# A change to a kernel

A Trainium2 kernel in raw Bass. Each change is traced through the code before it is run; then its result is given, and at the end why.

## The inputs

From the reference program:

~~~python
kernel_name = 'mk_vit_tower_d1_tok_img768_r4_e442e7'
~~~

The reference program's inputs, by name, type and shape:

~~~text
x: float32 [64, 3, 224, 224]
L0_tok_W: float32 [192, 768]
L0_tok_b: float32 [192]
L0_attn_qkv_w: float32 [576, 192]
L0_attn_qkv_b: float32 [576]
L0_attn_ln_g: float32 [192]
L0_attn_ln_b: float32 [192]
L0_ffn_W1: float32 [8, 768, 192]
L0_ffn_b1: float32 [8, 768]
L0_ffn_W2: float32 [8, 192, 768]
L0_ffn_b2: float32 [8, 192]
L0_ffn_Wr1: float32 [192, 192]
L0_ffn_br1: float32 [192]
L0_ffn_Wr2: float32 [8, 192]
L0_ffn_br2: float32 [8]
~~~

## The kernel

This version passes the check below. Parts that the changes do not touch are left out, as marked.

~~~python
from contextlib import ExitStack
import concourse.bass as bass
from concourse import mybir
F32 = mybir.dt.float32
F16 = mybir.dt.float16
BF16 = mybir.dt.bfloat16
U32 = mybir.dt.uint32
I32 = mybir.dt.int32
U16 = mybir.dt.uint16
ALU = mybir.AluOpType
ACT = mybir.ActivationFunctionType
AX = mybir.AxisListType
P = 128
IMAGES = 64
TOKENS = 196
DIM = 192
HI = DIM - P
# ... lines 18 to 20 left out
HEAD_DIM = 16
# ... lines 22 to 46 left out
EXPERTS = 8
HIDDEN = 768
FCH = HIDDEN // P
GT = 256
# ... lines 51 to 58 stand in the diff
XROW = 2 * DIM
TAIL = 8
ROW = XROW + 16
PART = HIDDEN // 2
PCHUNKS = FCH // 2
W1_COLS = 5 * PART
W2_COLS = PCHUNKS * DIM
# ... lines 66 to 77 stand in the diff
SPARE_TILES = SPARE_GROUPS * GTILES
HOT = 3
GATE_BLOCKS = 3
def wait(eng, sem, value):
    if not isinstance(value, int) or value > 0:
        eng.wait_ge(sem, value)
# ... lines 84 to 94 left out
        self.before = body + (k // STEPS) // 2
# ... lines 96 to 101 left out
        self.before = body + k // 2
class Router:
    def __init__(self, nc, ctx):
        def sb(name, shape, dt=F32):
            return ctx.enter_context(nc.sbuf_tensor(name, shape, dt))
        self.wr1 = sb("wr1", [P, 5, 2 * P], F16)
# ... lines 108 to 114 left out
        self.before = sb("before", [P, P], BF16)
# ... lines 116 to 129 left out
def attention_phase(nc, x_t, w_tok, w_qk_a, w_qk_b, w_v_a, w_v_b, b_tok, b_qk, b_v, ln_cols, row_consts, ident_in,
# ... lines 131 to 133 left out
    with ctx:
        def sb(name, shape, dt=F32):
            return ctx.enter_context(nc.sbuf_tensor(name, shape, dt))
        def ps(name, shape, dt=F32):
            return ctx.enter_context(nc.psum_tensor(name, shape, dt))
        def sem(name):
            return ctx.enter_context(nc.semaphore(name))
# ... lines 141 to 306 left out
        for which in range(2):
            for hh in range(HG):
                at = which * HI + hh * HEAD_DIM
# ... lines 310 to 325 left out
        def _(sp):
# ... lines 327 to 332 left out
            def store_parts(pr, low):
                if pr.there:
                    sp.wait_ge((plain_hi_ready, plain_lo_ready)[low], pr.u + 1)
# ... lines 336 to 346 left out
            def rows(dram, pr):
# ... lines 348 to 364 left out
            def load_part(body, which):
                wait(sp, part_ready, 3 * body)
                def part(dram, r0, r1):
                    return dram.rearrange("p e (t f) -> p (e t) f", t=2)[r0:r1, bass.ds(body, 1)].rearrange(
                        "p o f -> p (o f)")
# ... lines 370 to 474 left out
        def _(pe):
# ... lines 476 to 502 left out
            def transpose_xn(pr, n):
                if pr.there:
# ... lines 505 to 507 left out
                    for c in range(TILES):
                        last = nc.tensor.transpose(bank[:, c * HALF:(c + 1) * HALF], xn[:, c, n, :],
# ... lines 510 to 524 left out
            def project_v(pr, im, tiles):
# ... lines 526 to 532 left out
                if pr.there:
                    for c in tiles:
# ... lines 535 to 541 left out
                        last = nc.tensor.matmul(out, x_b[:, tokens], wv_bl[:], start=False, stop=True)
                    if c == 1:
                        last.then_inc(p_ready[im], 1)
            def transpose_back(st):
                if st.there:
# ... lines 547 to 549 left out
                    for u in range(2):
                        last = nc.tensor.transpose(m_bank[0:HALF, u * P:(u + 1) * P],
# ... lines 552 to 556 left out
            def scores(st, heads):
                if st.there:
# ... lines 559 to 561 left out
                    for hh in heads:
                        head = HG * st.group + hh
                        wait(pe, max_ready, HG * st.s + hh - 1)
                        for u in range(2):
                            last = nc.tensor.matmul(s_bank[hh % 2][0:HALF, u, 0:TOKENS],
# ... lines 567 to 570 left out
            def scores_less_max(st, heads):
                if st.there:
                    if heads[0] == 0:
                        pe.wait_ge(max_rows_ready, st.s + 1)
                    for hh in heads:
                        head = HG * st.group + hh
                        wait(pe, probs_ready, HG * st.s + hh - 1)
                        for v in range(2):
                            out = t_bank[hh % 2][0:HALF, v, 0:TOKENS]
                            last = nc.tensor.matmul(out, k_stack[st.q][:, head, head_cols(st, v)],
                                                    q_stack[st.q][:, head, head_cols(st)], start=True, stop=True)
                        last.then_inc(t_ready, 1)
            def mix(st):
                if st.there:
# ... lines 585 to 588 left out
                    for v in range(2):
                        for hh in range(HG):
                            last = nc.tensor.matmul(o_bank[32 * hh:32 * hh + 32, 0:TOKENS],
# ... lines 592 to 594 left out
            def transpose_max(st):
                if st.there:
                    pe.wait_ge(max_parts_ready, st.s + 1)
                    wait(pe, att_ready, st.s - 2)
                    for u in range(2):
                        last = nc.tensor.transpose(max_tr[:, u, 0:HALF], max_parts[st.odd][:, u, :],
# ... lines 601 to 648 left out
            def step(body, kk):
                if kk == -FILL:
                    fill_pipeline()
                scores(Step(body, kk, LOOK), (0, 1))
                mix(Step(body, kk, -1))
                transpose_back(Step(body, kk, -2))
                scores_less_max(Step(body, kk, 0), (0, 1))
                scores(Step(body, kk, LOOK), (2, 3))
                if kk >= 0:
                    between_heads(body, kk)
                scores_less_max(Step(body, kk, 0), (2, 3))
                transpose_max(Step(body, kk, 1))
                if kk >= 0:
                    after_heads(body, kk)
# ... lines 663 to 911 left out
        def _(act):
            def high_patches(pr, tile):
                if pr.there:
# ... lines 915 to 918 left out
                    cols = slice(tile * HALF, (tile + 1) * HALF)
# ... lines 920 to 951 left out
            def copy_max_rows(st):
                if st.there:
# ... lines 954 to 956 left out
                    cols = slice(st.image * TOKENS, (st.image + 1) * TOKENS)
# ... lines 958 to 1011 left out
            def high_part(body, which):
# ... lines 1013 to 1018 left out
                else:
                    nc.scalar.copy(pack[:, W1_COLS:W1_COLS + W2_COLS], stage_2[:]).then_inc(w_hi_ready, 1)
# ... lines 1021 to 1030 left out
            def step(body, kk):
                k = kk % STEPS
                if kk == -FILL:
                    fill_pipeline()
                copy_mixed(Step(body, kk, -1))
                high_maxima(Step(body, kk, 1))
                exponentials(Step(body, kk, 0), (0, 1))
                if k >= 3:
                    high_patches(Pair(body, kk, 3), k - 2)
                elif k == 0:
                    layernorm_n(Pair(body, kk, -2), (0, 1))
                elif k == 1:
                    take_high_tilde(Pair(body, kk, 1))
                exponentials(Step(body, kk, 0), (2, 3))
                copy_max_rows(Step(body, kk, 1))
                if k == 2:
                    high_patches(Pair(body, kk, 3), 0)
                if kk >= 0:
                    if k == 0:
                        take_high_plain(Pair(body, kk, 1))
                    elif k == 1:
                        layernorm_n(Pair(body, kk, -2), (2, 3))
                    elif k == 3:
                        high_rows(Pair(body, kk, -2))
                    elif k == 4:
                        take_xt_b(Pair(body, kk, 2))
                        split_high(Pair(body, kk, 2))
                    elif k == 5:
                        for i in range(BLOCKS):
                            take_qk(Pair(body, kk, 2), i)
                    if kk in (8, 9):
                        high_part(body, kk - 8)
            run_bodies(act, step)
        @block.gpsimd
        def _(pool):
# ... lines 1066 to 1088 left out
            def split_patches(pr, tiles):
                if pr.there:
                    for tile in tiles:
                        cols = slice(tile * HALF, (tile + 1) * HALF)
# ... lines 1093 to 1168 left out
def expert_phase(nc, packed, slots, total_rows, split_rows, router):
    ctx = ExitStack()
    with ctx:
        def sb(name, shape, dt=F32):
            return ctx.enter_context(nc.sbuf_tensor(name, shape, dt))
        def ps(name, shape, dt=F32):
            return ctx.enter_context(nc.psum_tensor(name, shape, dt))
        def sem(name):
            return ctx.enter_context(nc.semaphore(name))
        three = sb("three", [P, P], BF16)
# ... lines 1179 to 1204 left out
        expert_i = sb("expert_i", [P, NT], I32)
# ... lines 1206 to 1208 left out
        tiles_i = sb("tiles_i", [P, EXPERTS], I32)
        tiles_s = sb("tiles_s", [P, EXPERTS], I32)
# ... lines 1211 to 1218 left out
        hot = [sb(f"hot{i}", [P, SPARE_TILES, P], F16) for i in range(HOT)]
# ... lines 1220 to 1224 left out
        listed = sb("listed", [P, SPARE_TILES, EXPERTS, TJ], F16)
# ... lines 1226 to 1247 left out
        below = sb("below", [P, REST, TJ])
        valid = sb("valid", [P, REST, TJ])
# ... lines 1250 to 1256 stand in the diff
        gate_m = sb("gate_m", [P, TJ])
        gate_sum = sb("gate_sum", [P, TJ])
# ... lines 1259 to 1268 stand in the diff
        small_bank = ps("small_bank", [P, 512])
        score_ps = small_bank[:, 0:GTILES * EXPERTS].rearrange("p (j e) -> p j e", j=GTILES)
# ... lines 1271 to 1275 left out
        rows_in = [sem(f"rows_in{i}") for i in range(RING)]
# ... lines 1277 to 1285 left out
        place_ps_ready = sem("place_ps_ready")
        placed = sem("placed")
# ... lines 1288 to 1294 stand in the diff
        gate_step = sem("gate_step")
        mid_ready = sem("mid_ready")
        mh_ready = sem("mh_ready")
        ml_ready = sem("ml_ready")
        used = sem("used")
        evicted = sem("evicted")
        added = sem("added")
# ... lines 1302 to 1308 left out
        PLACE = 5
        PICK = 10
        TILES_KNOWN = 25
        LISTED = 6
# ... lines 1313 to 1325 stand in the diff
            def load_rows(g):
                if group_there(g):
                    q = g % RING
                    wait(sp, sent[q], SENT * (g // RING))
                    sp.dma_start(row[q][:, :, 0:XROW], split_rows[g:g + 1].rearrange("o (p j) e -> p (o j) e", p=P)
                                 ).then_inc(rows_in[q], 16)
            def load_tile(i):
                q = i % DEEP
                if i < FULL:
# ... lines 1335 to 1352 stand in the diff
                sp.dma_start(tail[q][:], slots[bass.ds(at, T), XROW:XROW + TAIL].rearrange("(j p) c -> p j c", p=P)
# ... lines 1354 to 1363 stand in the diff
            def transpose_rows(g):
                if group_there(g):
                    pe.wait_ge(rows_in[g % RING], 16 * (g // RING + 1))
                    wait(pe, xt_ready, g)
                    for b in range(3):
                        for j in range(GTILES):
                            last = nc.tensor.transpose(x_bank[:, b, j * P:(j + 1) * P],
                                                       row[g % RING][:, j, b * P:(b + 1) * P], router.ident16[:])
                    last.then_inc(xt_ps_ready, 1)
            def router_hidden(g):
                if group_there(g):
                    pe.wait_ge(xt_ready, g + 1)
                    wait(pe, rh_ready, 2 * g)
                    for n in range(2):
                        for b, x in enumerate((0, 1, 2, 0, 1)):
                            last = nc.tensor.matmul(r_bank[:, n, :], router.wr1[:, b, n * P:(n + 1) * P],
                                                    xt[g % 2][:, x, :], start=(b == 0), stop=(b == 4))
                    last.then_inc(r1_ready, 1)
            def router_scores(g):
                if group_there(g):
                    pe.wait_ge(rh_ready, 2 * (g + 1))
                    wait(pe, routed, ROUTE * (g - 1) + 1)
                    wait(pe, placed, PLACE * (g - 1) + 2)
                    for j in range(GTILES):
                        cols = slice(j * P, (j + 1) * P)
                        nc.tensor.matmul(score_ps[:, j, :], rh[g % 2][:, 0, cols], router.wr2[0][:], start=True,
                                         stop=False)
                        last = nc.tensor.matmul(score_ps[:, j, :], rh[g % 2][:, 1, cols], router.wr2[1][:], start=False,
                                                stop=True)
                    last.then_inc(score_ps_ready, 1)
            def count(g):
                if group_there(g):
                    q = g % 2
                    pe.wait_ge(routed, ROUTE * (g + 1))
                    wait(pe, placed, PLACE * (g - 1) + 2)
# ... lines 1399 to 1404 left out
            def list_others(e):
                if 0 <= e < EXPERTS:
                    pe.wait_ge(placed, PLACE * FGROUPS)
                    pe.wait_ge(hot_ready, e + 1)
                    for b in range(SPARE_TILES):
# ... lines 1410 to 1455 stand in the diff
                router_hidden(it)
                count(it - 1)
                if it + 1 < COMPUTE:
# ... lines 1459 to 1468 stand in the diff
                    elif c == 1:
                        count(it - 1)
                    elif c == 2:
# ... lines 1472 to 1479 stand in the diff
            for s in range(RING):
                nc.vector.memset(row[s][:, :, XROW:ROW], 0.0).then_inc(rows_set, 1)
            nc.vector.memset(three[:], 0.0).then_inc(consts_set, 1)
            for i in range(DEEP):
                nc.vector.memset(xe[i][HI:HI + 3, :], 1.0).then_inc(consts_set, 1)
# ... lines 1485 to 1488 left out
            nc.vector.memset(three[0:3, :], 1.0).then_inc(consts_set, 1)
            def route(g):
                if group_there(g):
# ... lines 1492 to 1504 left out
                    wait(dve, sent[g % RING], SENT * (g // RING))
                    nc.vector.tensor_copy(row[g % RING][:, :, XROW + 2:XROW + 4].bitcast(F32), top_at[:, :, 0:1]
# ... lines 1507 to 1529 left out
            def find_place(g):
                if group_there(g):
                    q = g % 2
                    dve.wait_ge(place_ps_ready, g + 1)
                    nc.vector.tensor_tensor(place[:], place_ps[:, 0:GTILES, :],
                                            carry[:].unsqueeze(1).to_broadcast([P, GTILES, EXPERTS]), ALU.add
                                            ).then_inc(placed, 1)
                    dve.wait_ge(placed, PLACE * g + 1)
                    nc.vector.tensor_tensor(carry[:], place_ps[:, 2, :], carry[:], ALU.add).then_inc(placed, 1)
                    shape = [P, GTILES, 2, EXPERTS]
                    nc.vector.tensor_tensor(picked[:], onehot[q][:], place[:].unsqueeze(2).to_broadcast(shape), ALU.mult
                                            ).then_inc(placed, 1)
                    dve.wait_ge(placed, PLACE * g + 3)
                    nc.vector.reduce_sum(spot_f[:].unsqueeze(3), picked[:], AX.X).then_inc(placed, 1)
                    dve.wait_ge(placed, PLACE * g + 4)
                    wait(dve, sent[g % RING], SENT * (g // RING))
                    nc.vector.tensor_copy(spot[g % RING][:], spot_f[:]).then_inc(placed, 1)
            def number_others(g):
                if 0 <= g < SPARE_GROUPS:
# ... lines 1549 to 1553 left out
                    dve.wait_ge(placed, PLACE * g + 1)
# ... lines 1555 to 1563 left out
            def place_others(part):
                shape = [P, SPARE_TILES, EXPERTS, TJ]
                if part == 0:
# ... lines 1567 to 1569 left out
                    nc.vector.tensor_scalar(column_i[:], number_i[:], 7, None, ALU.arith_shift_right
# ... lines 1571 to 1573 left out
                elif part == 1:
# ... lines 1575 to 1580 left out
                elif part == 2:
# ... lines 1582 to 1585 left out
            def mark_others(e):
                if 0 <= e < EXPERTS:
                    shape = [P, SPARE_TILES, P]
                    dve.wait_ge(listed_ready, LISTED)
                    wait(dve, spares_ready, e - HOT + 1)
                    nc.vector.tensor_tensor(hot[e % HOT][:], lane_no[:].unsqueeze(1).to_broadcast(shape),
                                            lane[:, :, e:e + 1].to_broadcast(shape), ALU.is_equal
                                            ).then_inc(hot_ready, 1)
# ... lines 1594 to 1600 stand in the diff
                    nc.vector.max(longest[:], waiting[:]).then_inc(selected, 1)
                    dve.wait_ge(selected, base + 2)
                    nc.vector.max_index(longest_at[:], longest[:], waiting[:]).then_inc(selected, 1)
                    dve.wait_ge(selected, base + 3)
                    nc.vector.tensor_copy(expert_f[:, i:i + 1], longest_at[:, 0:1]).then_inc(selected, 1)
                    nc.vector.tensor_copy(expert_i[:, i:i + 1], longest_at[:, 0:1]).then_inc(selected, 1)
                    dve.wait_ge(selected, base + 4)
                    nc.vector.tensor_scalar(is_longest[:], ids[:], expert_f[:, i:i + 1], None, ALU.is_equal
                                            ).then_inc(selected, 1)
                    dve.wait_ge(selected, base + 6)
                    nc.vector.tensor_tensor(starts[:], is_longest[:], taken[:], ALU.mult).then_inc(selected, 1)
                    nc.vector.scalar_tensor_tensor(taken[:], is_longest[:], float(T), taken[:], ALU.mult, ALU.add
                                                   ).then_inc(selected, 1)
                    dve.wait_ge(selected, base + 7)
                    nc.vector.reduce_sum(start[:], starts[:], AX.X).then_inc(selected, 1)
                    dve.wait_ge(selected, base + 9)
                    nc.vector.tensor_copy(base_i[:, i:i + 1], start[:]).then_inc(selected, 1)
            def plan_rest(part):
                def step(ins):
                    ins.then_inc(plan, 1)
                shape = [P, REST, EXPERTS]
                if part == 0:
                    dve.wait_ge(masks_set, 4)
                    dve.wait_ge(placed, PLACE * FGROUPS)
                    dve.wait_ge(selected, PICK * FULL)
                    step(nc.vector.tensor_tensor(counts[:], carry[:], first_slot[:], ALU.subtract))
                    step(nc.vector.tensor_tensor(done[:], taken[:], first_slot[:], ALU.subtract))
                    step(nc.vector.tensor_tensor(waiting[:], carry[:], taken[:], ALU.subtract))
# ... lines 1629 to 1635 stand in the diff
                    for s, by in enumerate((1, 2, 4)):
                        step(nc.vector.tensor_tensor(scan[s + 1][:, 4:], scan[s][:, 4:],
                                                     scan[s][:, 4 - by:4 + EXPERTS - by], ALU.add))
                        dve.wait_ge(plan, 7 + s)
                elif part == 1:
# ... lines 1641 to 1643 left out
                    dve.wait_ge(plan, 10)
# ... lines 1645 to 1647 left out
                    dve.wait_ge(plan, 12)
# ... lines 1649 to 1651 left out
                    dve.wait_ge(plan, 14)
                elif part == 2:
# ... lines 1654 to 1658 left out
                    step(nc.vector.tensor_scalar(expert_f[:, FULL:], rest_f[:], float(EXPERTS - 1), None, ALU.min))
                    dve.wait_ge(plan, 18)
                    step(nc.vector.reduce_sum(count_f[:].unsqueeze(2), past_count[:], AX.X))
                    step(nc.vector.reduce_sum(done_f[:].unsqueeze(2), past_done[:], AX.X))
                    dve.wait_ge(plan, 20)
                elif part == 3:
                    step(nc.vector.scalar_tensor_tensor(wanted[:], local[:], float(T), done_f[:], ALU.mult, ALU.add))
                    step(nc.vector.tensor_scalar(latest[:], count_f[:], float(T), 0.0, ALU.subtract, ALU.max))
                    dve.wait_ge(plan, 22)
                    step(nc.vector.tensor_tensor(offset[:], wanted[:], latest[:], ALU.min))
                    dve.wait_ge(plan, 23)
# ... lines 1670 to 1672 left out
                    dve.wait_ge(plan, 25)
                elif part == 4:
# ... lines 1675 to 1677 left out
                    dve.wait_ge(plan, 27)
# ... lines 1679 to 1683 left out
                    dve.wait_ge(plan, 29)
                elif part == 5:
# ... lines 1686 to 1689 left out
                    dve.wait_ge(plan, 33)
            def plan_spare_rows(part):
                def step(ins):
                    ins.then_inc(plan, 1)
                if part == 2:
                    dve.wait_ge(spares_ready, EXPERTS)
                    step(nc.vector.tensor_copy(other_row[:], spare_ps))
                    dve.wait_ge(plan, 34)
                elif part == 3:
# ... lines 1699 to 1702 left out
                    dve.wait_ge(plan, 35)
                    step(nc.vector.reduce_sum(other_f[:].unsqueeze(3), past_other[:], AX.X))
                elif part == 4:
# ... lines 1706 to 1708 left out
                    dve.wait_ge(plan, 37)
                    step(nc.vector.tensor_tensor(harmless[:], spread[:], other_f[:], ALU.add))
                    dve.wait_ge(plan, 38)
                    step(nc.vector.tensor_tensor(instead[:], unused[:], harmless[:], ALU.mult))
            def take_low_mid(n):
                dve.wait_ge(mh_ready, n + 1)
                wait(dve, used, n - MID + 1)
                nc.vector.scalar_tensor_tensor(ml[n % MID][:], mid_bank[n % MID_PS][:], 0.0, mh[n % MID][:],
                                               ALU.max, ALU.subtract).then_inc(ml_ready, 1)
            def tile_gates(i):
                q = i % 2
                words = tail[i % DEEP][:].rearrange("p j c -> p (j c)").bitcast(F32).rearrange("p (j c) -> p j c", j=TJ)
                token = tail[i % DEEP][:].rearrange("p j c -> p (j c)").bitcast(I32).rearrange("p (j c) -> p j c", j=TJ)
                base = gate_steps(i)
                dve.wait_ge(tail_in[i % DEEP], 16 * (i // DEEP + 1))
                if i == FULL:
                    dve.wait_ge(plan, PLAN)
                nc.vector.scalar_tensor_tensor(gate_m[:], words[:, :, 1], expert_f[:, i:i + 1], words[:, :, 2],
                                               ALU.is_equal, ALU.mult).then_inc(gate_step, 1)
                if i >= FULL:
                    nc.vector.tensor_tensor(kept[:], token[:, :, 0], keep[:, i - FULL, :], ALU.bitwise_and
                                            ).then_inc(gate_step, 1)
                    dve.wait_ge(gate_step, base + 2)
                    wait(dve, added, 16 * TJ * (i - 1))
                    nc.vector.tensor_tensor(dest[q][:], kept[:], instead[:, i - FULL, :], ALU.bitwise_or
                                            ).then_inc(gate_step, 1)
                    nc.vector.tensor_tensor(gate_sum[:], gate_m[:], words[:, :, 3], ALU.add).then_inc(gate_step, 1)
                    dve.wait_ge(gate_step, base + 4)
                    nc.vector.tensor_tensor(gate[q][:], gate_sum[:], valid[:, i - FULL, :], ALU.mult
                                            ).then_inc(gate_step, 1)
                else:
                    dve.wait_ge(gate_step, base + 1)
# ... lines 1741 to 1779 stand in the diff
                if group_there(g):
                    act.wait_ge(xt_ps_ready, g + 1)
# ... lines 1782 to 1795 left out
                    nc.scalar.activation(expd[q][:], gap[q][:], ACT.Exp).then_inc(expd_ready, 1)
            def copy_edge(i):
# ... lines 1798 to 1804 stand in the diff
                wait(act, used, n - MID + 1)
# ... lines 1806 to 1817 stand in the diff
                router_relu(it)
# ... lines 1819 to 1840 stand in the diff
                           allow_small_or_imprecise_dtypes=True).then_inc(masks_set, 1)
            nc.gpsimd.iota(row_no[:], [[P, TJ]], base=0, channel_multiplier=1,
                           allow_small_or_imprecise_dtypes=True).then_inc(masks_set, 1)
            nc.gpsimd.iota(lane_no[:], [[1, P]], base=0, channel_multiplier=0,
                           allow_small_or_imprecise_dtypes=True).then_inc(masks_set, 1)
            nc.gpsimd.iota(token_f[:].rearrange("p (g j) -> p g j", g=SPARE_GROUPS), [[GT, SPARE_GROUPS], [1, GTILES]],
                           base=0, channel_multiplier=GTILES, allow_small_or_imprecise_dtypes=True
                           ).then_inc(masks_set, 1)
            pool.wait_ge(rows_set, RING)
            def number_tokens(g):
                if group_there(g):
                    wait(pool, sent[g % RING], SENT * (g // RING))
                    nc.gpsimd.iota(row[g % RING][:, :, XROW:XROW + 2].bitcast(I32), [[1, GTILES], [0, 1]], base=GT * g,
                                   channel_multiplier=GTILES).then_inc(token_ready, 1)
            def send(g):
                if group_there(g):
                    pool.wait_ge(placed, PLACE * (g + 1))
                    pool.wait_ge(gates_ready, GATES * (g + 1))
                    pool.wait_ge(token_ready, g + 1)
                    for j in range(GTILES):
                        for k in range(2):
                            nc.gpsimd.indirect_dma_start(
                                out=slots,
                                out_offset=bass.IndirectOffsetOnAxis(ap=spot[g % RING][:, j, k:k + 1], axis=0),
                                in_=row[g % RING][:, j, :].bitcast(U16), in_offset=None).then_inc(sent[g % RING], 16)
            def add_rows(i):
                if tile_there(i):
                    q = i % 2
                    token = tail[i % DEEP][:].rearrange("p j c -> p (j c)").bitcast(U32).rearrange(
                        "p (j c) -> p j c", j=TJ)
                    pool.wait_ge(evicted, TJ * (i + 1))
                    pool.wait_ge(gate_step, gate_steps(i + 1))
                    wait(pool, added, 16 * TJ * i)
                    for j in range(TJ):
                        to = token[:, j, 0:1] if i < FULL else dest[q][:, j:j + 1].bitcast(U32)
# ... lines 1876 to 1885 stand in the diff
    slots = nc.dram_tensor("slots", (EXPERTS * CAP, ROW), U16).ap()
    stack_parts = nc.dram_tensor("stack_parts", (2, P, 2 * BLOCKS * COLS), F16).ap()
    split = nc.dram_tensor("split_rows", (ROWS_ALL, XROW), F16).ap()
    def by_pair(rows):
        return rows.rearrange("(u c p) e -> u c p e", c=TILES, p=HALF)
    with ExitStack() as ctx:
        router = Router(nc, ctx)
        attention_phase(nc, x_t, w_tok, w_qk_a, w_qk_b, w_v_a, w_v_b, b_tok, b_qk, b_v, ln_cols, row_consts, ident,
                        w1_a, w1_b, w2, b1, wr1_a, wr1_b, br1, wr2_a, wr2_b, br2, b2, expert_ids, packed, slots,
                        stack_parts, by_pair(out), by_pair(split), router)
        expert_phase(nc, packed, slots, out, split.rearrange("(g t) e -> g t e", t=GT), router)
def layout(x, L0_tok_W, L0_tok_b, L0_attn_qkv_w, L0_attn_qkv_b, L0_attn_ln_g, L0_attn_ln_b, L0_ffn_W1, L0_ffn_b1,
# ... lines 1898 to 1905 left out
    w_v = qkv_w[2 * DIM:].T
# ... lines 1907 to 1915 left out
    w2 = np.asarray(L0_ffn_W2).reshape(EXPERTS, DIM, FCH, P).transpose(3, 0, 2, 1)
# ... lines 1917 to 1951 left out
~~~

## The check

Each version is built for the chip and then run in the instruction-level simulator with its race detector on. The run must end, and the outputs must be finite and agree with the reference within bounds. A version can fail by a data race, a semaphore race, a deadlock, NaN or inf, wrong values, a read of memory that it has not written, or a refusal by the build. The simulator fills memory that was never written with NaN and refuses most reads of bytes that still belong to an earlier tile.

## Change 1, to the kernel above

~~~diff
--- before.py
+++ after.py
@@ -51,8 +51,12 @@
 GTILES = GT // P
 ROWS_ALL = IMAGES * TOKENS
 FGROUPS = ROWS_ALL // GT
-T = 512
+T = 256
 TJ = T // P
+BANK = 512
+CH = BANK // T
+TSTEPS = FCH // CH
+SHIFT = 8
 NT = (2 * ROWS_ALL + EXPERTS * (T - 1)) // T
 FULL = (2 * ROWS_ALL - EXPERTS * (T - 1) + T - 1) // T
 CAP = ROWS_ALL
@@ -66,12 +70,13 @@
 BIAS_COLS = DIM // 2
 PACK = W1_COLS + 2 * W2_COLS + BIAS_COLS
 LAG = 2
-DEEP = 3
+DEEP = 3 * CH
 MID = 4
 MID_PS = 3
 RING = 8
-SELECT = EXPERTS
+SELECT = (EXPERTS * (T - 1) + 2 * GT) // (2 * GT)
 COMPUTE = SELECT + 2
+OFFSET = FCH * COMPUTE + (FCH - TSTEPS)
 REST = NT - FULL
 AHEAD = 4
 SPARE_GROUPS = 2 * T // GT
@@ -1250,7 +1255,7 @@
         keep = sb("keep", [P, REST, TJ], I32)
         unused = sb("unused", [P, REST, TJ])
         instead = sb("instead", [P, REST, TJ], I32)
-        wst = [sb(f"wst{i}", [P, 2, PACK], BF16) for i in range(DEEP)]
+        weights = sb("weights", [P, 2 * EXPERTS, PACK], BF16)
         xT = [sb(f"xT{i}", [P, 3, T], F16) for i in range(DEEP)]
         xe = [sb(f"xe{i}", [HI + 3, T], F16) for i in range(DEEP)]
         tail = [sb(f"tail{i}", [P, TJ, TAIL], U16) for i in range(DEEP)]
@@ -1259,10 +1264,10 @@
         gate = [sb(f"gate{i}", [P, TJ]) for i in range(2)]
         kept = sb("kept", [P, TJ], I32)
         dest = [sb(f"dest{i}", [P, TJ], I32) for i in range(2)]
-        mh = [sb(f"mh{i}", [P, T], BF16) for i in range(MID)]
-        ml = [sb(f"ml{i}", [P, T], BF16) for i in range(MID)]
+        mh = [sb(f"mh{i}", [P, BANK], BF16) for i in range(MID)]
+        ml = [sb(f"ml{i}", [P, BANK], BF16) for i in range(MID)]
         y_out = [sb(f"y_out{i}", [P, TJ, DIM]) for i in range(2)]
-        mid_bank = [ps(f"mid_bank{i}", [P, 512]) for i in range(MID_PS)]
+        mid_bank = [ps(f"mid_bank{i}", [P, BANK]) for i in range(MID_PS)]
         y_bank = [ps(f"y_bank{i}", [P, 2, 256]) for i in range(2)]
         x_bank = ps("x_bank", [P, 512]).bitcast(F16)[:, 0:3 * GT].rearrange("p (b n) -> p b n", b=3)
         r_bank = ps("r_bank", [P, 2, GT])
@@ -1288,7 +1293,7 @@
         sent = [sem(f"sent{i}") for i in range(RING)]
         selected = sem("selected")
         plan = sem("plan")
-        w_in = [sem(f"w_in{i}") for i in range(DEEP)]
+        w_in = sem("w_in")
         xT_in = [sem(f"xT_in{i}") for i in range(DEEP)]
         tail_in = [sem(f"tail_in{i}") for i in range(DEEP)]
         xe_ready = sem("xe_ready")
@@ -1313,13 +1318,18 @@
         LIST_AT = 2 * COMPUTE
         PLAN = 39
         SENT = 16 * 2 * GTILES
-        ITERATIONS = NT + COMPUTE
+        LAST = (TSTEPS * NT + OFFSET) // FCH
+        REST_AT = FGROUPS + 1
         def gate_steps(i):
             return 2 * min(i, FULL) + 5 * max(i - FULL, 0)
         def group_there(g):
             return 0 <= g < FGROUPS
         def tile_there(i):
             return 0 <= i < NT
+        def groups_for(i):
+            return SELECT + -(-T * i // (2 * GT))
+        def y_at(i, j):
+            return y_bank[(i * TJ + j) // 2 % 2][:, j % 2, 0:DIM]
         block = ctx.enter_context(nc.Block())
         @block.sync
         def _(sp):
@@ -1335,18 +1345,15 @@
                     sp.wait_ge(selected, PICK * (i + 1))
                 else:
                     sp.wait_ge(plan, TILES_KNOWN)
-                e = sp.value_load(expert_i[0:1, i:i + 1], min_val=0, max_val=EXPERTS - 1)
                 at = sp.value_load(base_i[0:1, i:i + 1], min_val=0, max_val=EXPERTS * CAP - T)
-                wait(sp, used, FCH * (i - DEEP + 1))
+                wait(sp, used, TSTEPS * (i - DEEP + 1))
                 wait(sp, xe_ready, i - DEEP + 1)
-                sp.dma_start(wst[q][:], packed.rearrange("(e t) p n -> e t p n", t=2)[bass.ds(e, 1)]
-                             .rearrange("o t p n -> p (o t) n")).then_inc(w_in[q], 16)
                 if i == 0:
-                    for g in range(SELECT - 1):
+                    for g in range(SELECT):
                         sp.wait_ge(sent[g], SENT)
-                last = i + SELECT - 1
-                if last < FGROUPS:
-                    sp.wait_ge(sent[last % RING], SENT * (last // RING + 1))
+                elif i < FULL and groups_for(i) > groups_for(i - 1):
+                    g = groups_for(i) - 1
+                    sp.wait_ge(sent[g % RING], SENT * (g // RING + 1))
                 sp.dma_start_transpose(xT[q][:].bitcast(U16), slots[bass.ds(at, T), 0:XROW]).then_inc(xT_in[q], 16)
                 wait(sp, gate_step, gate_steps(i - DEEP + 1))
                 wait(sp, added, 16 * TJ * (i - DEEP + 1))
@@ -1354,10 +1361,14 @@
                              ).then_inc(tail_in[q], 16)
             for g in range(AHEAD):
                 load_rows(g)
-            for it in range(ITERATIONS):
+            loaded = 0
+            for it in range(LAST):
                 load_rows(it + AHEAD)
-                if tile_there(it - SELECT):
-                    load_tile(it - SELECT)
+                while loaded < FULL and groups_for(loaded) == it:
+                    load_tile(loaded)
+                    loaded += 1
+            for i in range(FULL, NT):
+                load_tile(i)
             sp.wait_ge(added, 16 * TJ * NT)
         @block.tensor
         def _(pe):
@@ -1410,46 +1421,63 @@
                         last = nc.tensor.matmul(spare_ps[:, e, :], hot[e % HOT][:, b, :], listed[:, b, e, :],
                                                 start=(b == 0), stop=(b == SPARE_TILES - 1))
                     last.then_inc(spares_ready, 1)
+            expert = {}
+            def find_expert(i):
+                if tile_there(i):
+                    if i < FULL:
+                        pe.wait_ge(selected, PICK * (i + 1))
+                    else:
+                        pe.wait_ge(plan, TILES_KNOWN)
+                    expert[i] = pe.value_load(expert_i[0:1, i:i + 1], min_val=0, max_val=EXPERTS - 1)
+            def part(i, t):
+                return weights[:].rearrange("p (e t) n -> p e t n", t=2)[:, bass.ds(expert[i], 1), t, :].rearrange(
+                    "p o n -> p (o n)")
             def hidden(n):
-                i, c = n // FCH, n % FCH
+                i = n // TSTEPS
                 q = i % DEEP
-                if c == 0:
-                    pe.wait_ge(w_in[q], 16 * (i // DEEP + 1))
+                if n % TSTEPS == 0:
+                    if i == 0:
+                        pe.wait_ge(w_in, 16 * EXPERTS)
                     pe.wait_ge(xT_in[q], 16 * (i // DEEP + 1))
                 wait(pe, ml_ready, n - MID_PS + 1)
-                o = mid_bank[n % MID_PS][:]
-                def w(b, k=P):
-                    at = b * PART + (c % PCHUNKS) * P
-                    return wst[q][0:k, c // PCHUNKS, at:at + P].bitcast(F16)
-                nc.tensor.matmul(o, w(0), xT[q][:, 0, :], start=True, stop=False)
-                nc.tensor.matmul(o, w(1), xT[q][:, 1, :], start=False, stop=False)
-                nc.tensor.matmul(o, w(2), xT[q][:, 2, :], start=False, stop=False)
-                nc.tensor.matmul(o, w(3), xT[q][:, 0, :], start=False, stop=False)
-                if c == 0:
-                    pe.wait_ge(xe_ready, i + 1)
-                nc.tensor.matmul(o, w(4, HI + 3), xe[q][:], start=False, stop=True).then_inc(mid_ready, 1)
+                for k in range(CH):
+                    c = n % TSTEPS * CH + k
+                    o = mid_bank[n % MID_PS][:, k * T:(k + 1) * T]
+                    def w(b, rows=P):
+                        at = b * PART + (c % PCHUNKS) * P
+                        return part(i, c // PCHUNKS)[0:rows, at:at + P].bitcast(F16)
+                    nc.tensor.matmul(o, w(0), xT[q][:, 0, :], start=True, stop=False)
+                    nc.tensor.matmul(o, w(1), xT[q][:, 1, :], start=False, stop=False)
+                    nc.tensor.matmul(o, w(2), xT[q][:, 2, :], start=False, stop=False)
+                    nc.tensor.matmul(o, w(3), xT[q][:, 0, :], start=False, stop=False)
+                    if c == 0:
+                        pe.wait_ge(xe_ready, i + 1)
+                    last = nc.tensor.matmul(o, w(4, HI + 3), xe[q][:], start=False, stop=True)
+                last.then_inc(mid_ready, 1)
             def project(n):
-                i, c = n // FCH, n % FCH
-                q = i % DEEP
+                i = n // TSTEPS
                 pe.wait_ge(ml_ready, n + 1)
-                if c == 0:
-                    wait(pe, evicted, TJ * i)
-                at = W1_COLS + (c % PCHUNKS) * DIM
-                high = wst[q][:, c // PCHUNKS, at:at + DIM]
-                low = wst[q][:, c // PCHUNKS, W2_COLS + at:W2_COLS + at + DIM]
-                for j in range(TJ):
-                    cols = slice(j * P, (j + 1) * P)
-                    o = y_bank[j // 2][:, j % 2, 0:DIM]
-                    nc.tensor.matmul(o, mh[n % MID][:, cols], high, start=(c == 0 and j % 2 == 0), stop=False,
-                                     skip_group_check=True)
-                    nc.tensor.matmul(o, mh[n % MID][:, cols], low, start=False, stop=False, skip_group_check=True)
-                    last = nc.tensor.matmul(o, ml[n % MID][:, cols], high, start=False, stop=False,
-                                            skip_group_check=True)
+                if n % TSTEPS == 0:
+                    wait(pe, evicted, TJ * (i - CH + 1))
+                for k in range(CH):
+                    c = n % TSTEPS * CH + k
+                    at = W1_COLS + (c % PCHUNKS) * DIM
+                    high = part(i, c // PCHUNKS)[:, at:at + DIM]
+                    low = part(i, c // PCHUNKS)[:, W2_COLS + at:W2_COLS + at + DIM]
+                    for j in range(TJ):
+                        cols = slice(k * T + j * P, k * T + (j + 1) * P)
+                        o = y_at(i, j)
+                        nc.tensor.matmul(o, mh[n % MID][:, cols], high, start=(c == 0 and j % 2 == 0), stop=False,
+                                         skip_group_check=True)
+                        nc.tensor.matmul(o, mh[n % MID][:, cols], low, start=False, stop=False, skip_group_check=True)
+                        last = nc.tensor.matmul(o, ml[n % MID][:, cols], high, start=False, stop=False,
+                                                skip_group_check=True)
                 if c == FCH - 1:
+                    biases = weights[:].rearrange("p (e t) n -> p e t n", t=2)[:, bass.ds(expert[i], 1), :,
+                                                                              PACK - BIAS_COLS:]
                     for j in range(TJ):
-                        last = nc.tensor.matmul(y_bank[j // 2][:, j % 2, 0:DIM], three[:],
-                                                wst[q][:, :, PACK - BIAS_COLS:], start=False, stop=True,
-                                                skip_group_check=True)
+                        last = nc.tensor.matmul(y_at(i, j), three[:], biases.rearrange("p o t n -> p (o t) n"),
+                                                start=False, stop=True, skip_group_check=True)
                 last.then_inc(used, 1)
             transpose_rows(0)
             for it in range(COMPUTE):
@@ -1459,10 +1487,10 @@
                     transpose_rows(it + 1)
                 router_scores(it)
             pe.wait_ge(consts_set, CONSTS)
-            for it in range(COMPUTE, ITERATIONS + 1):
+            for it in range(COMPUTE, LAST + 1):
                 for c in range(FCH):
-                    n = FCH * (it - COMPUTE) + c
-                    if 0 <= n < FCH * NT:
+                    n = FCH * it + c - OFFSET
+                    if 0 <= n < TSTEPS * NT:
                         hidden(n)
                     if c == 0:
                         transpose_rows(it)
@@ -1472,8 +1500,10 @@
                         router_hidden(it)
                     elif c == 4:
                         router_scores(it)
-                    list_others(FCH * (it - FULL - SELECT) + c - LAG)
-                    if 0 <= n - LAG < FCH * NT:
+                    list_others(FCH * (it - REST_AT) + c - LAG)
+                    if (n + 1) % TSTEPS == 0:
+                        find_expert((n + 1) // TSTEPS)
+                    if 0 <= n - LAG < TSTEPS * NT:
                         project(n - LAG)
         @block.vector
         def _(dve):
@@ -1594,7 +1624,7 @@
             def select(i):
                 if 0 <= i < FULL:
                     base = PICK * i
-                    dve.wait_ge(placed, PLACE * (i + SELECT - 1) + 2)
+                    dve.wait_ge(placed, PLACE * (groups_for(i) - 1) + 2)
                     wait(dve, selected, base)
                     nc.vector.tensor_tensor(waiting[:], carry[:], taken[:], ALU.subtract).then_inc(selected, 1)
                     dve.wait_ge(selected, base + 1)
@@ -1629,7 +1659,7 @@
                     dve.wait_ge(plan, 3)
                     step(nc.vector.tensor_scalar(tiles_i[:], waiting[:], float(T - 1), None, ALU.add))
                     dve.wait_ge(plan, 4)
-                    step(nc.vector.tensor_scalar(tiles_s[:], tiles_i[:], 9, None, ALU.arith_shift_right))
+                    step(nc.vector.tensor_scalar(tiles_s[:], tiles_i[:], SHIFT, None, ALU.arith_shift_right))
                     dve.wait_ge(plan, 5)
                     step(nc.vector.tensor_copy(scan[0][:, 4:], tiles_s[:]))
                     dve.wait_ge(plan, 6)
@@ -1741,39 +1771,40 @@
                     nc.vector.tensor_tensor(gate[q][:], gate_m[:], words[:, :, 3], ALU.add).then_inc(gate_step, 1)
             def evict(i):
                 q = i % 2
-                dve.wait_ge(used, FCH * (i + 1))
+                dve.wait_ge(used, TSTEPS * (i + 1))
                 dve.wait_ge(gate_step, gate_steps(i + 1))
                 wait(dve, added, 16 * TJ * (i - 1))
-                for j in (2, 3):
-                    nc.vector.tensor_scalar(y_out[q][:, j, :], y_bank[j // 2][:, j % 2, 0:DIM], gate[q][:, j:j + 1],
+                for j in range(TJ // 2, TJ):
+                    nc.vector.tensor_scalar(y_out[q][:, j, :], y_at(i, j), gate[q][:, j:j + 1],
                                             None, ALU.mult).then_inc(evicted, 1)
-            for it in range(ITERATIONS + 1):
-                i = it - COMPUTE
+            for it in range(LAST + 1):
                 for c in range(FCH):
+                    n = FCH * it + c - OFFSET
+                    i = n // TSTEPS
                     if tile_there(i):
-                        take_low_mid(FCH * i + c)
+                        take_low_mid(n)
+                    if n % TSTEPS == 1 and tile_there(i - 1):
+                        evict(i - 1)
+                    if n % TSTEPS == TSTEPS - CH and tile_there(i):
+                        tile_gates(i)
                     if c == 0:
                         gates(it - 1)
-                    elif c == 1:
-                        if tile_there(i - 1):
-                            evict(i - 1)
                     elif c == 2:
                         find_place(it - 1)
                     elif c == 3:
                         number_others(it - 1)
-                        select(it - SELECT)
-                    elif c == 4:
-                        if tile_there(i):
-                            tile_gates(i)
+                        for tile in range(FULL):
+                            if groups_for(tile) == it:
+                                select(tile)
                     elif c == 5:
                         route(it)
-                    if it == FULL + SELECT:
+                    if it == REST_AT:
                         plan_rest(c)
-                    elif it == FULL + SELECT + 1:
+                    elif it == REST_AT + 1:
                         plan_spare_rows(c)
                     elif it == LIST_AT:
                         place_others(c)
-                    mark_others(FCH * (it - FULL - SELECT) + c)
+                    mark_others(FCH * (it - REST_AT) + c)
         @block.scalar
         def _(act):
             def take_xt(g):
@@ -1798,7 +1829,7 @@
                 if tile_there(i):
                     q = i % DEEP
                     act.wait_ge(xT_in[q], 16 * (i // DEEP + 1))
-                    wait(act, used, FCH * (i - DEEP + 1))
+                    wait(act, used, TSTEPS * (i - DEEP + 1))
                     nc.scalar.copy(xe[q][0:HI, :], xT[q][0:HI, 1, :]).then_inc(xe_ready, 1)
             def take_high_mid(n):
                 act.wait_ge(mid_ready, n + 1)
@@ -1806,12 +1837,15 @@
                 nc.scalar.activation(mh[n % MID][:], mid_bank[n % MID_PS][:], ACT.Relu).then_inc(mh_ready, 1)
             def evict(i):
                 q = i % 2
-                act.wait_ge(used, FCH * (i + 1))
+                act.wait_ge(used, TSTEPS * (i + 1))
                 act.wait_ge(gate_step, gate_steps(i + 1))
                 wait(act, added, 16 * TJ * (i - 1))
-                for j in (0, 1):
-                    nc.scalar.mul(y_out[q][:, j, :], y_bank[j // 2][:, j % 2, 0:DIM], gate[q][:, j:j + 1]
+                for j in range(TJ // 2):
+                    nc.scalar.mul(y_out[q][:, j, :], y_at(i, j), gate[q][:, j:j + 1]
                                   ).then_inc(evicted, 1)
+            for e in range(EXPERTS):
+                act.dma_start(weights[:, 2 * e:2 * e + 2, :], packed[2 * e:2 * e + 2].rearrange("t p n -> p t n")
+                              ).then_inc(w_in, 16)
             take_xt(0)
             for it in range(COMPUTE):
                 gap_exponentials(it - 1)
@@ -1819,22 +1853,23 @@
                 if it + 1 < COMPUTE:
                     take_xt(it + 1)
             act.wait_ge(consts_set, CONSTS)
-            copy_edge(0)
-            for it in range(COMPUTE, ITERATIONS + 1):
-                i = it - COMPUTE
+            for i in range(CH):
+                copy_edge(i)
+            for it in range(COMPUTE, LAST + 1):
                 for c in range(FCH):
+                    n = FCH * it + c - OFFSET
+                    i = n // TSTEPS
                     if tile_there(i):
-                        take_high_mid(FCH * i + c)
+                        take_high_mid(n)
+                    if n % TSTEPS == 1 and tile_there(i - 1):
+                        evict(i - 1)
+                    if n >= 0 and n % TSTEPS == TSTEPS - 1:
+                        copy_edge(i + CH)
                     if c == 0:
                         gap_exponentials(it - 1)
                         take_xt(it)
-                    elif c == 1:
-                        if tile_there(i - 1):
-                            evict(i - 1)
                     elif c == 2:
                         router_relu(it)
-                    elif c == 5:
-                        copy_edge(i + 1)
         @block.gpsimd
         def _(pool):
             nc.gpsimd.iota(tile_no[:], [[1, REST]], base=0, channel_multiplier=0,
@@ -1876,10 +1911,14 @@
                         nc.gpsimd.indirect_dma_start(
                             out=total_rows, out_offset=bass.IndirectOffsetOnAxis(ap=to, axis=0),
                             in_=y_out[q][:, j, :], in_offset=None, compute_op=ALU.add).then_inc(added, 16)
-            for it in range(ITERATIONS + 1):
+            for it in range(LAST + 1):
                 number_tokens(it)
-                add_rows(it - COMPUTE - 1)
-                send(it - 1)
+                for c in range(FCH):
+                    n = FCH * it + c - OFFSET
+                    if n % TSTEPS == 1:
+                        add_rows(n // TSTEPS - 1)
+                    if c == 2:
+                        send(it - 1)
 def build(nc, x_t, w_tok, w_qk_a, w_qk_b, w_v_a, w_v_b, b_tok, b_qk, b_v, ln_cols, row_consts, ident, w1_a, w1_b, w2, b1,
           wr1_a, wr1_b, br1, wr2_a, wr2_b, br2, b2, expert_ids, out):
     packed = nc.dram_tensor("packed", (2 * EXPERTS, P, PACK), BF16).ap()
~~~

### Trace

1. The hunks, in order.
 - Constants: T=256, TJ=2, CH=2, TSTEPS=3, NT=105, FULL=91, REST=14, DEEP=6, SELECT=4, COMPUTE=6, OFFSET=39.
 - `wst` (three slots) becomes the resident `weights` [P,16,PACK].
 - `mh`, `ml` and `mid_bank` keep 512 columns.
 - `w_in` becomes one semaphore. LAST=(315+39)//6=59, REST_AT=50. New helpers are `groups_for` and `y_at`.
 - SP: `load_tile` loses its weight load, gets new `sent` waits and a new schedule.
 - PE: `find_expert`, `part`, `hidden` over two halves of a bank, `project` into `y_at`, a looser `evicted` wait.
 - DVE: `select`, the shift, `evict`, the loop schedule.
 - ACT: `evict`, the weight loads, `copy_edge`, the loop.
 - Pool: the placement of `add_rows` and `send`.

2. Space. PACK = 1920+1152+96 = 3168, so `weights` takes 16*3168*2 = 101376 bytes per partition against 38016 before. `row` is 12800, `xT` 9216, `mh`+`ml` 8192, `xe`, `y_out` and `hot` about 3072 each. The printed large buffers reach about 141 KB of the roughly 208 KiB usable; the unprinted ones are lists and small tables, so the full total cannot be formed, but nothing comes near the limit. The PSUM banks are 3 mid, 2 y, `x_bank`, `r_bank`, `small_bank`: eight, unchanged.

3. Weights. ACT issues eight DMAs, each `.then_inc(w_in, 16)`. PE waits `pe.wait_ge(w_in, 16 * EXPERTS)` = 128 before tile 0. Only the full total is awaited, so the shared semaphore cannot pass early. Nothing rewrites `weights`. The source shape [P,2,PACK] matches the destination. This closes on that wait.

4. Is there always a full tile to pick? `groups_for(i)` = 4+ceil(i/2). After that many groups, 512*groups_for(i)-256*i >= 2048 pairs wait, above 8*255=2040, so some expert holds at least 256. `groups_for(90)` = 49 = FGROUPS. `find_place(it-1)` at c=2 precedes `select` at c=3 of the same `it`. The shift of 8 matches T=256.

5. Are rows in DRAM before the transpose load? Tile 0 waits for groups 0..3. Tile 1 has `groups_for`=5 and waits for group 4; tile 2 adds none; tile 3 waits for group 5. Tile 89 waits for group 48 on sent[0] >= 64*7. The rest tiles follow on the same engine behind these waits. Closed.

6. Can the schedule lock? At SP step s the tiles are 2s-9 and 2s-8. Tile 2s-8 needs `used` >= 3*(2s-13), which PE posts when n=6s-38, so it=s, c=1. Its `added` wait needs `add_rows(2s-14)`, which Pool reaches at n=6s-38, it=s, c=1, ahead of `send(s-1)` at c=2. PE at that point uses tile 2s-13, loaded at SP step s-2, and its rows were issued at s-4. No cycle there.
 At the tail, `find_expert(91)` sits at n=272 (it=51, c=5), while plan reaches 25 at it=50, c=3. `plan_spare_rows(2)` at it=51, c=2 needs `list_others(7)` at PE it=51, c=3. There `hidden(270)` needs `ml_ready` 268, produced by DVE at it=51, c=0, and `mark_others(7)` runs at c=1. No cycle.

7. `expert` lookups. `find_expert(0)` runs at n=-1, `find_expert(1)` at n=2, before `hidden(3)`. Each waits `selected >= PICK*(i+1)`, which covers `expert_i`. `project` still uses the older dictionary entry. How registers are held is not printed.

8. The two halves in `mid_bank`. k=1 with `start=True` clears bits over the whole bank, and the Trainium skill's PSUM page says bits, not data, are cleared. The k=0 group has already ended, so its data stays. `last.then_inc(mid_ready, 1)` comes after both halves. In `project`, only j=0 starts at c=0; j=1 finds clear bits and overwrites. Values close.

9. Loosened `evicted`. Tile i uses `y_bank[i%2]`, because (2i+j)//2%2 = i%2. It must follow both evictions of tile i-2. The wait is `TJ*(i-1)`. Could ACT's eviction of i-1 stand in for DVE's of i-2? ACT's needs `used` 3i, so `ml_ready` 3i, so `take_low_mid(3i-1)`. DVE issues `evict(i-2)` at n=3i-2, before that. The mirrored case holds through `mh_ready`. No ambiguous count.

10. Which banks do the two evictions read? ACT: `for j in range(TJ // 2)` gives j=0, reading `y_at(i, 0)` = `y_bank[i%2][:, 0, 0:192]`. DVE: `for j in range(TJ // 2, TJ)` gives j=1, reading `y_at(i, 1)` = `y_bank[i%2][:, 1, 0:192]`. `y_bank` is [P, 2, 256] fp32, 2 KiB per partition, one bank. Both reads cover all 128 partitions of the same bank, in disjoint columns. Before, ACT read j=0,1 in `y_bank[0]` and DVE read j=2,3 in `y_bank[1]`: separate banks.

11. Does anything order the two reads? ACT waits `used >= 3(i+1)`, `gate_step >= gate_steps(i+1)` and `added >= 32(i-1)`. DVE waits the same three values. Neither waits for the other's `evicted` increment.
 For tile 0, ACT reaches `evict(0)` at n=4 after `take_high_mid(4)`, and DVE reaches it at n=4 after `take_low_mid(4)`. DVE's `take_low_mid(4)` follows ACT's `mh` of step 4, but ACT's `evict(0)` comes after that `mh`, so it is left free beside DVE's. Both usually stand on `used >= 3`, posted by `project(2)` at PE n=4, and are released together. The same occurs for every later tile.
 The Trainium skill's PSUM page says two engines on one bank and quadrant at once collide, ScalarE read with VectorE read included, disjoint columns included, and that the hardware does not arbitrate. So the suspicion stands: an unordered pair on one bank.

12. Remaining places. `gate[q]` rewritten by `tile_gates(i)` against ACT's read in `evict(i-2)`: the DVE write follows `take_low_mid(3i+1)`, which waits on an ACT result issued after that eviction. `copy_edge(i+2)` at n=3i+2 runs after its tile's load was issued, at SP step 5+ceil(i/2). `mh` and `ml` reuse is held by `used`, n-MID+1. All close.

13. Weighing. Schedule, counts, sums and space close. The fault is the split of one `y_bank` between ACT and DVE in `evict`, with no order between them, met from tile 0 and repeated for all 105 tiles. The remaining doubt is whether the check flags two reads of one bank. The forecast is a PSUM bank conflict, reported as a data race.

Verdict before the run: it fails with a data race (chance of passing: 13 in 100).

### Result

The version failed with a data race.

~~~text
PsumBankConflict: PSUM bank conflict (core 0): DVE READ(y_bank0) and the earlier Activation READ(y_bank0) both use PSUM bank 3, partitions 0-31, and nothing orders them: the earlier instruction is Activation instruction #2006 and engine DVE is only synchronized with Activation instructions through #2005.
Prior Instruction I-55353 : ACT Activation wait:S[gate_step]>=2 out=[dt.float32@y_out0_set:[[384, 128], [1, 192]]] in=[dt.float32@y_bank0_set:[[512, 128], [1, 192]], 0, dt.float32@gate0_set:[[2, 128], [1, 1]], 0] func=ActivationFunctionType.Identity  update:S[evicted]++1
Current Instruction I-50131 : DVE TensorScalarPtr wait:S[gate_step]>=2 out=[dt.float32@y_out0_set+192:[[384, 128], [1, 192]]] in=[dt.float32@y_bank0_set+256:[[512, 128], [1, 192]], dt.float32@gate0_set+1:[[2, 128], [1, 1]]] op0=AluOpType.mult reverse0=False op1=AluOpType.bypass reverse1=False apply_transpose=False is_tensor_scalar_addr=False is_scalar_tensor_tensor=False is_tensor_tensor_scan=False negate_second_output=False  update:S[evicted]++1
~~~

## Trying a fix

Steps 10 and 11 found this fault. The message's Activation #2006 reads `y_bank0` at column 0, DVE reads it at column 256, both in bank 3, and DVE is synchronized only through #2005. DVE's `evict` must wait for ACT's eviction of the same tile.

~~~diff
--- before.py
+++ after.py
@@ -1775,4 +1775,5 @@
                 dve.wait_ge(gate_step, gate_steps(i + 1))
                 wait(dve, added, 16 * TJ * (i - 1))
+                dve.wait_ge(evicted, TJ * i + TJ // 2)
                 for j in range(TJ // 2, TJ):
                     nc.vector.tensor_scalar(y_out[q][:, j, :], y_at(i, j), gate[q][:, j:j + 1],
~~~

Before its own `evict(i)`, DVE has given `evicted` at most i counts, so 2i+1 requires ACT's read of tile i. ACT's next eviction needs `used` 3(i+2), which needs a later DVE step, so the count is unambiguous. ACT's eviction waits on nothing DVE posts later, so no cycle arises. No space is added. A fault in the rest tiles, hidden because the run stopped at tile 0, is the main risk. Chance of passing: 79 in 100.

The patched version passed the check.

The run confirms that ordering DVE's read behind ACT's removes the conflict and that the tiles after 0 pass too; the patched version was not run on a chip. The patch cures the fault: the new wait counts ACT's eviction of the same tile. It gives up the overlap of the two evictions of a tile. The matching wait could stand in ACT's `evict` instead, which no run tested.

## Why change 1 failed

The deciding rule is from the message and the Trainium skill's PSUM page: accesses by two engines to one bank and quadrant at the same time collide, reads included, and the check refuses two that nothing orders. That page measured the error and wrong data in colliding reads, so evictions that overlap in time would be expected to give both on a chip; this kernel was not run there. Before the change, `y_bank[j // 2]` with `TJ` of 4 gave each engine its own bank.

The trace in hindsight. Steps 10 and 11 decided it, and the run settles step 13's doubt: the checker does flag two reads of one bank.
Step 6, "its rows were issued at s-4", is false: tile 2s-13 needs `groups_for` = s-2 groups, the newest is s-3, and Pool issues `send(s-3)` at iteration s-2. Its no-cycle finding survives, since s-2 precedes s.
Step 12, "at SP step 5+ceil(i/2)", is false for i+2 >= 91: tiles 91 to 104 load after the SP loop.
Step 7 left register holding to unprinted code, and step 2's space total stayed partial; the build got past both, and the patched version passed.

To carry over. When a change alters how a tile's sub-tiles fall on the PSUM banks, recompute which bank each engine accesses; two engines need separate banks or quadrants, or a wait between them, even if both only read disjoint columns.
